# A change to a kernel

A Trainium2 kernel in Tile. Each change is traced through the code before it is run; then its result is given, and at the end why.

## The inputs

From the reference program:

~~~python
kernel_name = 'mk_gps_d2_gnn_r8_40cd40'
~~~

The reference program's inputs, by name, type and shape:

~~~text
x: float32 [1250, 512]
src: int32 [40000]
dst: int32 [40000]
edge_attr_8: float32 [40000, 8]
L0_gnn_Wq: float32 [512, 512]
L0_gnn_bq: float32 [512]
L0_gnn_Wk: float32 [512, 512]
L0_gnn_bk: float32 [512]
L0_gnn_Wv: float32 [512, 512]
L0_gnn_bv: float32 [512]
L0_gnn_Wo: float32 [512, 512]
L0_gnn_bo: float32 [512]
L0_gnn_ln_att_g: float32 [512]
L0_gnn_ln_att_b: float32 [512]
L0_gnn_ln_ff_g: float32 [512]
L0_gnn_ln_ff_b: float32 [512]
L0_gnn_W1: float32 [1024, 512]
L0_gnn_b1: float32 [1024]
L0_gnn_W2: float32 [512, 1024]
L0_gnn_b2: float32 [512]
L0_mix_Wq: float32 [512, 8, 64]
L0_mix_bq: float32 [8, 64]
L0_mix_Wk: float32 [512, 8, 64]
L0_mix_bk: float32 [8, 64]
L0_mix_Wv: float32 [512, 8, 64]
L0_mix_bv: float32 [8, 64]
L0_mix_Wo: float32 [8, 64, 512]
L0_mix_bo: float32 [512]
L0_mix_ln1_scale: float32 [512]
L0_mix_ln1_bias: float32 [512]
L0_mix_W1: float32 [512, 256]
L0_mix_b1: float32 [256]
L0_mix_W2: float32 [256, 512]
L0_mix_b2: float32 [512]
L0_mix_ln2_scale: float32 [512]
L0_mix_ln2_bias: float32 [512]
L0_ffn_ln_g: float32 [512]
L0_ffn_ln_b: float32 [512]
L0_ffn_Wq: float32 [512, 512]
L0_ffn_Wk: float32 [512, 512]
L0_ffn_Wv: float32 [512, 512]
L0_ffn_Wo: float32 [512, 512]
L0_ffn_qn_g: float32 [64]
L0_ffn_kn_g: float32 [64]
L0_ffn_gate_W: float32 [512, 8]
L0_ffn_gate_b: float32 [8]
L0_ffn_W1: float32 [8, 512, 256]
L0_ffn_b1: float32 [8, 256]
L0_ffn_W2: float32 [8, 256, 512]
L0_ffn_b2: float32 [8, 512]
L1_gnn_W_gcn: float32 [512, 512]
L1_gnn_b_gcn: float32 [512]
L1_gnn_W_dense: float32 [512, 512]
L1_gnn_b_dense: float32 [512]
L1_mix_w_qkv: float32 [1536, 512]
L1_mix_w_proj: float32 [512, 512]
L1_mix_b_proj: float32 [512]
L1_mix_w_q: float32 [8, 64]
L1_mix_w_k: float32 [8, 64]
L1_ffn_w_q: float32 [512, 512]
L1_ffn_keys: float32 [8, 256, 2, 32]
L1_ffn_weight_down_embed: float32 [8192, 512]
L1_ffn_weight_up_embed: float32 [8192, 512]
~~~

## The kernel

This version passes the check below. Parts that the changes do not touch are left out, as marked.

~~~python
import math
from contextlib import ExitStack
import numpy as np
import concourse.bass as bass
import concourse.tile as tile
from concourse import mybir
from concourse.masks import make_identity
from concourse._compat import with_exitstack
F32 = mybir.dt.float32
BF16 = mybir.dt.bfloat16
I32 = mybir.dt.int32
U32 = mybir.dt.uint32
AF = mybir.ActivationFunctionType
OP = mybir.AluOpType
AX = mybir.AxisListType
PSUM = bass.MemoryType.PSUM
DRAM = bass.MemoryType.DRAM
SYNC = mybir.DependencyInfo(mybir.DependencyClass.Sync, mybir.DependencyReason.DATA)
P = 128
N = 1250
NP = 1280
NT = NP // P
TAIL = N - (NT - 1) * P
C = 512
KC = C // P
H = 8
D = C // H
E = 40000
EF = E // P
EC = EF + 1
EREM = E - EF * P
B = 3
# ... lines 33 to 41 stand in the diff
CHUNKS = ((0, 512), (512, 512), (1024, 256))
GROUPS = ((0, 4), (4, 4), (8, 2))
NEXP = 8
TOPK = 16
NKEYS = 256
HG = 32
COLS = {}
# ... lines 49 to 55 left out
MIX_ROWS = ("mix_bk", "mix_bv", "mix_bo", "ln1_s", "ln1_b", "mix_b2", "ln2_s", "ln2_b")
# ... lines 57 to 59 left out
def tile_gps_layers(ctx: ExitStack, tc: tile.TileContext, a, out):
    nc = tc.nc
    const = ctx.enter_context(tc.tile_pool(name="const", bufs=1))
    s_psum = ctx.enter_context(ExitStack())
    psum = s_psum.enter_context(tc.tile_pool(name="psum", bufs=1, space=PSUM))
    dram = ctx.enter_context(tc.tile_pool(name="dram", bufs=1, space=DRAM))
    def ps_mm(shape=(P, 512), name="mm"):
        return psum.tile(list(shape), F32, tag="mm", bufs=3, name=name)
    def ps_pairs(name):
# ... lines 69 to 74 stand in the diff
    nc.vector.memset(ones, 1.0)
    diff = const.tile([P, P], F32, name="diff")
    nc.gpsimd.iota(diff, pattern=[[1, P]], base=0, channel_multiplier=-1,
                   allow_small_or_imprecise_dtypes=True)
    spread = const.tile([H, KC, P], F32, name="spread")
    for m in range(KC):
        for e in range(2):
            nc.vector.tensor_copy(spread[:, m, e * D:(e + 1) * D],
                                  ident[:H, 2 * m + e:2 * m + e + 1].to_broadcast([H, D]))
    own_head = const.tile([P, KC, H], F32, name="own_head")
    nc.gpsimd.memset(own_head, 0.0)
    for m in range(KC):
        for e in range(2):
            nc.gpsimd.memset(own_head[e * D:(e + 1) * D, m, 2 * m + e:2 * m + e + 1], 1.0)
    to_head = const.tile([P, H], F32, name="to_head")
    nc.gpsimd.memset(to_head, 0.0)
    for g in range(P // HG):
        nc.vector.tensor_copy(to_head[g * HG:g * HG + H], ident[g * HG:g * HG + H, g * HG:g * HG + H])
# ... lines 93 to 97 left out
        c0 = COLS[name][0] + j
        return cols[p0:p1, c0:c0 + n]
    def rows_bc(pool, src, n, width=C, name="rows", eng=nc.sync):
        t = pool.tile([P, n, width], F32, name=name)
        eng.dma_start(t.rearrange("p r c -> p (r c)"),
                          bass.AP(tensor=src.tensor, offset=src.offset, ap=[[0, P], [1, n * width]]))
        return t
    def load_w(pool, name, kc, n, tag="w", bufs=None, eng=nc.sync):
        t = pool.tile([P, kc, n], F32, tag=tag, name=name, bufs=bufs)
        eng.dma_start(t, a[name].rearrange("(c p) o -> p c o", p=P))
        return t
# ... lines 109 to 133 left out
    def transposed(dst, tiles, t, gain=None, shift=None):
        ps = ps_tr((P, KC, P))
        for c in range(KC):
            nc.tensor.transpose(ps[:, c, :], tiles[:, c * P:(c + 1) * P], ident)
        to = dst[:, :, t * P:(t + 1) * P]
# ... lines 139 to 141 left out
            for c in range(KC):
                nc.vector.tensor_scalar(to[:, c, :], ps[:, c, :], col(gain, c), col(shift, c),
                                        op0=OP.mult, op1=OP.add)
    def mm(ps, pairs):
        for i, (l, r) in enumerate(pairs):
            nc.tensor.matmul(ps, lhsT=l, rhs=r, start=i == 0, stop=i == len(pairs) - 1)
    def node_mm(ps, xT, t, w, n0=0, n1=C):
# ... lines 149 to 179 stand in the diff
        nc.scalar.dma_start(t[:, :EF], src[0:EF * P].rearrange(
            "(p j) k -> p j k" if width > 1 else "(p j) -> p j", j=EF))
        tail = src[EF * P:E]
        nc.scalar.dma_start(t[:EREM, EF] if width > 1 else t[:EREM, EF:EC],
                          tail if width > 1 else tail[:, None])
        return t
    src_i = edge_column("src_i", a["src"], 1, I32, 0)
    dst_i = edge_column("dst_i", a["dst"], 1, I32, 0)
    wgt = edge_column("wgt", a["edge_attr_8"], H, F32, -BIG)
    spare_i = pe.tile([P, G + 1], I32, name="spare_i")
    nc.gpsimd.iota(spare_i, pattern=[[P, G + 1]], base=NKEY, channel_multiplier=1)
    spare = pe.tile([P, G + 1], F32, name="spare")
    nc.vector.tensor_copy(spare, spare_i)
    key = pe.tile([P, EC], F32, name="key")
# ... lines 194 to 200 stand in the diff
    nc.vector.tensor_tensor(keyrel[:, :whole].rearrange("p (s g) -> p s g", g=G),
                            key[:, :whole].rearrange("p (s g) -> p s g", g=G),
                            spare[:, None, :G].to_broadcast([P, EC // G, G]), op=OP.subtract)
    if whole < EC:
        nc.vector.tensor_tensor(keyrel[:, whole:], key[:, whole:], spare[:, :EC - whole], op=OP.subtract)
    for c0 in range(0, EC, P):
        cn = min(P, EC - c0)
        ps = ps_tr((P, P))
        nc.tensor.transpose(ps[:cn, :], key[:, c0:c0 + cn], ident)
        kt = ptmp.tile([P, P], F32, tag="kt", name="kt", bufs=2)
        nc.vector.tensor_copy(kt[:cn], ps[:cn, :])
        nc.scalar.dma_start(key_d[c0:c0 + cn, :], kt[:cn])
    mx = pe.tile([P, H], F32, name="mx")
    nc.vector.tensor_reduce(mx, wgt.rearrange("p j h -> p h j"), axis=AX.X, op=OP.max)
    ps = ps_tr((P, P))
    nc.tensor.transpose(ps[:H, :], mx, ident)
    mxt = pe.tile([H, 1], F32, name="mxt")
    nc.vector.tensor_reduce(mxt, ps[:H, :], axis=AX.X, op=OP.max)
    ps = ps_tr((P, P))
    nc.tensor.matmul(ps[:, :H], lhsT=mxt[:, 0:1].to_broadcast([H, P]), rhs=ident[:H, :H],
                     start=True, stop=True)
    nc.vector.tensor_scalar(mx, ps[:, :H], -1.0, WSHIFT, op0=OP.mult, op1=OP.add)
    nc.vector.tensor_tensor(wgt, wgt, mx[:, None, :].to_broadcast([P, EC, H]), op=OP.add)
    nc.scalar.activation(wgt, wgt, AF.Exp)
    w3 = pe.tile([P, EC, W3], BF16, name="w3")
    nc.gpsimd.memset(w3, 0.0)
    nc.gpsimd.memset(w3[:, :, H:H + 1], 1.0)
    for i in range(3):
        part = w3[:, :, i * CH:i * CH + H]
# ... lines 230 to 232 left out
    upto = pe.tile([P, B, P], BF16, name="upto")
    nc.vector.memset(upto, 1.0)
    nc.vector.tensor_scalar(upto[:, B - 1, :], diff, 0.0, None, op0=OP.is_le)
    s_tmp.close()
    pew = s_edge.enter_context(tc.tile_pool(name="edgew", bufs=2, side="right"))
    scattered = []
    def scatter_edges():
# ... lines 240 to 246 stand in the diff
        def add_pairs(acc, eq, n, weights, start):
            for k in range(n):
                nc.tensor.matmul(acc[:, k, :], lhsT=eq[:, k * P:(k + 1) * P], rhs=weights,
                                 start=start and k == 0, stop=True, skip_group_check=True)
        def own(acc, kr, k0, c0, g, cnt, fresh):
            for c in range(g):
                n = (c + 1) * P
                eq = pew.tile([P, B * P], BF16, name="eq", bufs=3)
                nc.vector.scalar_tensor_tensor(
                    eq[:, :n], kr[:, k0 * P:k0 * P + n], key[:, c0 + c:c0 + c + 1],
                    upto[:, B - 1 - c:, :].rearrange("p c x -> p (c x)"), op0=OP.is_equal, op1=OP.mult,
                    accum_out=cnt[:, c:c + 1])
                add_pairs(acc, eq, c + 1, w3[:, c0 + c, :], fresh and c == 0)
        def across(acc, kr, k0, n, c0, g, weights, cnt, fresh):
            for c in range(g):
                eq = pew.tile([P, B * P], BF16, name="eqx", bufs=3)
                nc.vector.tensor_scalar(eq[:, :n * P], kr[:, k0 * P:(k0 + n) * P],
                                        key[:, c0 + c:c0 + c + 1], None, op0=OP.is_equal, op1=OP.add,
                                        accum_out=cnt[:, c:c + 1])
                add_pairs(acc, eq, n, weights(c), fresh and c == 0)
        def scatter(acc, cnt, c0, g, place):
            tot = pew.tile([P, B, CH], F32, name="tot", bufs=NB)
# ... lines 269 to 271 left out
            nc.vector.scalar_tensor_tensor(row[:, :g], cnt[:, :g], 1.0, keyrel[:, c0:c0 + g],
# ... lines 273 to 276 left out
            for c in range(g):
                st = nc.gpsimd.indirect_dma_start(
                    out=adj, out_offset=bass.IndirectOffsetOnAxis(ap=idx[:, c:c + 1], axis=0),
                    in_=tot[:, c, :], in_offset=None, compute_op=OP.add)
                for x in cur + near:
                    tc.declare_no_dep(st.ins, x.ins, reason="rows of a batch and of the one next to it differ")
                for x in (scattered[-2] if len(scattered) > 1 else []):
                    tc.add_manual_dep(st.ins, x.ins.name, SYNC, reason="rows of batches may agree")
# ... lines 285 to 287 left out
        for c0 in range(0, EC, G):
            g = min(B, EC - c0)
            o0 = c0 + g
            og = min(B, EC - o0)
            n0 = o0 + og
            ng = min(B, EC - n0)
            kr = load_keys(c0)
            acc = even or ps_pairs("even")
            cnt = pew.tile([P, B], F32, name="cnte")
            own(acc, kr, 0, c0, g, cnt, even is None)
# ... lines 298 to 300 left out
            scatter(acc, cnt, c0, g, 0)
            even = None
            if og:
                odd = ps_pairs("odd")
                own(odd, kr, g, o0, og, cnts[:, 1], True)
                if ng:
                    wx = pew.tile([P, B, W3], BF16, name="wx")
                    nc.vector.scalar_tensor_tensor(
                        wx[:, :og], cnts[:, 0, :og, None].to_broadcast([P, og, W3]), 0.0,
# ... lines 310 to 312 left out
                cnt = pew.tile([P, B], F32, name="cnto")
                nc.vector.tensor_reduce(cnt[:, :og], cnts[:, :3 if ng else 2, :og].rearrange("p k c -> p c k"),
                                        axis=AX.X, op=OP.add)
                scatter(odd, cnt, o0, og, B)
            yield
    edges = scatter_edges()
    def pump(n):
        for _ in range(n):
            next(edges, None)
    with tc.tile_pool(name="mix", bufs=1) as pm, tc.tile_pool(name="mixw", bufs=2) as pw:
        nc.vector.memset(xn[:, NT - 1, :], 0.0)
# ... lines 324 to 332 stand in the diff
        def load_x(t):
            x_t = pw.tile([P, C], F32, tag="x_t", name="x_t")
            if t == NT - 1:
                nc.vector.memset(x_t, 0.0)
                nc.sync.dma_start(x_t[:TAIL], a["x"][t * P:N, :])
            else:
                nc.sync.dma_start(x_t, a["x"][t * P:(t + 1) * P, :])
            return x_t
        for t in range(NT):
            norm(pw, xn[:, t, :], xn[:, t, :], 1e-5, "ln0")
            transposed(xnT, xn[:, t, :], t)
        pump(1)
        eps = 1e-3
        bqe = pm.tile([P, KC], F32, name="bqe")
# ... lines 347 to 349 left out
        kp = pm.tile([P, NT, C], F32, tag="b", name="kp")
        va = pm.tile([P, NT, H, D + 1], F32, tag="c", name="va")
        nc.gpsimd.memset(va[:, :, :, D:D + 1], 1.0)
        for t in range(NT):
            ps = ps_mm()
            node_mm(ps, xnT, t, wk)
# ... lines 356 to 358 left out
            node_mm(ps, xnT, t, wv)
            nc.vector.tensor_tensor(va[:, t, :, :D], ps.rearrange("p (h d) -> p h d", h=H),
                                    row("mix_bv").rearrange("p (h d) -> p h d", h=H), op=OP.add)
            pump(1)
        kv = pm.tile([P, KC, 2, D + 1], F32, name="kv")
        nc.gpsimd.memset(kv, 0.0)
        for j in range(KC):
            ps = ps_mm((P, 2, D + 1), name="kvps")
            for t in range(NT):
                n = TAIL if t == NT - 1 else P
                nc.tensor.matmul(ps, lhsT=kp[:n, t, j * P:(j + 1) * P], rhs=va[:n, t, 2 * j:2 * j + 2, :],
                                 start=t == 0, stop=t == NT - 1)
            nc.any.tensor_copy(kv[:D, j, 0, :], ps[:D, 0, :])
            nc.any.tensor_copy(kv[D:, j, 1, :], ps[D:, 1, :])
            pump(1)
        wq = load_w(pm, "L0_mix_Wq", KC, C, bufs=2)
        qpT = pm.tile([P, KC, NP], F32, tag="c", name="qpT")
        for c0, cn in CHUNKS:
# ... lines 377 to 382 left out
        wo = load_w(pm, "L0_mix_Wo", KC, C, bufs=2)
        w1 = load_w(pm, "L0_mix_W1", KC, 256, bufs=2)
        b2b = rows_bc(pm, a["gnn_rows"][2:3], 1, name="gnn_b2")[:, 0, :]
        nc.vector.tensor_tensor(b2b, row("ln2_b"), b2b, op=OP.add)
        h = pm.tile([P, NT, C], F32, tag="b", name="h")
        hT = pm.tile([P, KC, NP], F32, tag="a", name="hT")
        for t in range(NT):
            tc0 = slice(t * P, (t + 1) * P)
            at = pw.tile([P, H, D], F32, tag="at", name="at")
            rden = pw.tile([P, H], F32, tag="rden", name="rden")
            for i in range(2):
                ps = ps_mm((P, 4, D + 1), name="num")
# ... lines 395 to 397 left out
                nc.vector.reciprocal(rden[:, 4 * i:4 * i + 4], ps[:, :, D])
                nc.vector.tensor_tensor(at[:, 4 * i:4 * i + 4, :], ps[:, :, :D],
                                        rden[:, 4 * i:4 * i + 4, None].to_broadcast([P, 4, D]), op=OP.mult)
# ... lines 401 to 403 left out
            node_mm(ps, aT, 0, wo)
            nc.vector.tensor_tensor(h[:, t, :], ps, xn[:, t, :], op=OP.add)
# ... lines 406 to 409 left out
        w2 = load_w(pm, "L0_mix_W2", 2, C, bufs=2)
        hid = pm.tile([P, 2, NP], F32, tag="c", name="hid")
        for c0, cn in CHUNKS:
# ... lines 413 to 417 left out
        for t in range(NT):
            x_t = load_x(t)
            ps = ps_mm()
            node_mm(ps, hid, t, w2)
            f = pw.tile([P, C], F32, tag="f", name="f")
            nc.vector.tensor_tensor(f, ps, h[:, t, :], op=OP.add)
            nc.vector.tensor_tensor(f, f, row("mix_b2"), op=OP.add)
            norm_affine(pw, f, f, 1e-6, row("ln2_s"), b2b, "ln2")
            nc.vector.tensor_tensor(f, f, x_t, op=OP.add)
            nc.sync.dma_start(xm_d[t * P:(t + 1) * P, :], f)
            pump(1)
    def half(e):
# ... lines 430 to 435 stand in the diff
        gbv = rows_bc(pq, a["gnn_rows"][0:2], 2, name="gbv")
        wk = load_w(pq, "gnn_WkT", KC, C, bufs=3)
        wq = load_w(pq, "gnn_WqT", KC, C, bufs=3)
        wv = load_w(pq, "gnn_WvT", KC, C, bufs=3)
        zT = pq.tile([P, KC, NP], F32, name="zT", bufs=1)
        for t in range(NT):
            z = pq.tile([P, C], F32, tag="z", name="z")
            norm(pq, z, xn[:, t, :], 1e-5, "lnz")
            transposed(zT, z, t, "att_g", "att_b")
            xb = pq.tile([P, C], F32, tag="xb", name="xb")
            nc.vector.tensor_tensor(xb, xn[:, t, :], gbv[:, 1, :], op=OP.add)
            nc.scalar.dma_start(xb_d[t * P:(t + 1) * P, :], xb)
        for c0, cn in CHUNKS:
            for m in range(KC):
                ps = ps_mm()
                chan_mm(ps[:, :cn], wk, m, zT, c0, cn)
                nc.vector.tensor_scalar(kT[:, m, c0:c0 + cn], ps[:, :cn], col("gnn_bk", m), None, op0=OP.add)
                ps = ps_mm()
                chan_mm(ps[:, :cn], wq, m, zT, c0, cn)
                qs = pq.tile([P, 512], F32, tag="qs", name="qs", bufs=3)
                nc.scalar.activation(qs[:, :cn], ps[:, :cn], AF.Identity, bias=col("gnn_bq", m))
                nc.sync.dma_start(q_d[:, m, c0:c0 + cn], qs[:, :cn])
# ... lines 458 to 464 stand in the diff
        wg = load_w(pq, "gcn_WgT", KC, C, bufs=3)
        wd = load_w(pq, "L1_gnn_W_dense", KC, C, bufs=3)
        wqn = load_w(pq, "l1_Wq", KC, C, bufs=3)
        for m in range(KC):
            ps = ps_mm()
            mm(ps, [(wg[:, c, m * P:(m + 1) * P], wd[:, c, :]) for c in range(KC)])
            qs = pq.tile([P, 512], F32, tag="qs", name="qs", bufs=3)
            nc.scalar.copy(qs, ps)
            nc.sync.dma_start(wgd_d[:, m, :], qs)
            pump(1)
        ps = ps_mm()
        mm(ps, [(col("gcn_b", c).to_broadcast([P, P]), wd[:, c, :]) for c in range(KC)])
# ... lines 477 to 479 left out
        nc.sync.dma_start(bsum_d, qs)
        bd = pq.tile([P, KC, H], F32, name="bd")
        nc.vector.tensor_tensor(bd, own_head, col("l1_wq", 0, 4)[:, :, None].to_broadcast([P, KC, H]), op=OP.mult)
        ps = ps_tr((P, KC, H))
        for m in range(KC):
            mm(ps[:, m, :], [(wqn[:, c, m * P:(m + 1) * P], bd[:, c, :]) for c in range(KC)])
        nc.scalar.copy(fold_q[:, :, :H], ps)
        pump(EC)
# ... lines 488 to 513 stand in the diff
            nc.vector.tensor_scalar(tiles[t][2], cnt, 0.0, -BIG, op0=OP.is_equal, op1=OP.mult)
        def score(t, m):
# ... lines 516 to 521 stand in the diff
            scores[t, m] = sc
        def maxima(t, m):
# ... lines 524 to 532 stand in the diff
            scores[t, m] = exs, low
        def exponentials(t, m):
            exs, low = scores[t, m]
            for e in range(2):
                nc.scalar.activation(exs[e], exs[e], AF.Exp, bias=low[:, e:e + 1], scale=-1.0)
        def weigh(t, m):
            sl, den = tiles[t][0], tiles[t][3]
            exs = scores.pop((t, m))[0]
            for e in range(2):
                hd = 2 * m + e
                nc.vector.scalar_tensor_tensor(exs[e], exs[e], 1.0, sl[:, :, hd], op0=OP.mult, op1=OP.mult,
                                               accum_out=den[:, hd:hd + 1])
            weights[t, m] = exs
        def turn(t, m, e):
            wT = pw.tile([P, NT, P], F32, tag="wT", name="wT", bufs=3)
# ... lines 548 to 563 stand in the diff
            if m == 0:
                tiles[t].append(pw.tile([P, KC, P], F32, tag="attT", name="attT"))
            nc.scalar.copy(tiles[t][4][:, m, :], av[:, 0, :])
        def divisors(t):
            den = tiles[t][3]
            nc.vector.scalar_tensor_tensor(den, den, 0.0, den, op0=OP.is_equal, op1=OP.add)
            nc.vector.reciprocal(den, den)
            ps = ps_one()
            nc.tensor.transpose(ps[:H, 0, :], den, ident)
# ... lines 573 to 575 left out
        def spread_divisors(t):
# ... lines 577 to 579 left out
            bs = pa.tile([P, KC, P], F32, name="bs")
            nc.scalar.copy(bs, ps)
            tiles[t].append(bs)
        def divide(t):
            attT, rd, bs = tiles.pop(t)[4:]
            nc.vector.tensor_tensor(attT, attT, bs, op=OP.mult)
            nc.sync.dma_start(att_d[:, :, t * P:(t + 1) * P], attT)
# ... lines 587 to 591 left out
        with tc.manual_schedule(engines={nc.tensor.engine, nc.vector.engine, nc.scalar.engine}):
            mark(0, count(0))
            score(*steps[0])
            for i in range(n + 4):
                now, last, turned, gone, done = (stage(i, b) for b in range(5))
# ... lines 597 to 603 left out
                if turned:
                    turn(*turned, 1)
                    av = values(*turned)
                if nxt:
                    score(*nxt)
                if now:
                    exponentials(*now)
                    if now[1] == KC - 1 and now[0] + 1 < NT:
                        cnt = count(now[0] + 1)
                if turned:
                    keep(*turned, av)
# ... lines 615 to 617 left out
                if now and now[1] == KC - 1 and now[0] + 1 < NT:
                    mark(now[0] + 1, cnt)
# ... lines 620 to 624 left out
    psum = s_psum.enter_context(tc.tile_pool(name="psum2", bufs=1, space=PSUM))
    def ps_acc(shape=(P, 512), name="acc"):
        return psum.tile(list(shape), F32, tag="acc", bufs=2, name=name)
    X = ctx.enter_context(tc.tile_pool(name="X", bufs=1)).tile([P, NT, C], F32, name="X")
    s_y = ctx.enter_context(ExitStack())
    yT = s_y.enter_context(tc.tile_pool(name="fy", bufs=1)).tile([P, KC, NP], F32, name="yT")
    s_fw = s_y.enter_context(ExitStack())
    pfw = s_fw.enter_context(tc.tile_pool(name="fw", bufs=1, side="right"))
# ... lines 633 to 663 left out
    with tc.tile_pool(name="gff", bufs=1) as pf, tc.tile_pool(name="gffw", bufs=2) as pw:
        zT = pf.tile([P, KC, NP], F32, name="zT2")
        wo = load_w(pf, "gnn_WoT", KC, C)
        inputs, zs = {}, {}
        def fetch(t):
            attT = pw.tile([P, KC, P], F32, tag="attT", name="attT", bufs=5)
            nc.sync.dma_start(attT, att_d[:, :, t * P:(t + 1) * P])
            xb = pw.tile([P, C], F32, tag="xb", name="xb", bufs=5)
            nc.sync.dma_start(xb, xb_d[t * P:(t + 1) * P, :])
            inputs[t] = attT, xb
        def fetch_xm(t):
            inputs[t] = pw.tile([P, C], F32, tag="xm", name="xm")
            nc.sync.dma_start(inputs[t], xm_d[t * P:(t + 1) * P, :])
        def first_layer(c, m):
# ... lines 678 to 681 left out
            chan_mm(ps[:, :cn], w1, m, zT, c0, cn)
# ... lines 683 to 685 left out
        w1 = load_w(pf, "gnn_W1T", KC, 1024, tag="w1")
        hTs, early = {}, {}
        with tc.manual_schedule(engines={nc.tensor.engine, nc.vector.engine, nc.scalar.engine}):
            for t in range(NT + 2):
                if t < NT:
                    attT, xb = inputs.pop(t)
                    ps = ps_mm()
                    node_mm(ps, attT, 0, wo)
# ... lines 694 to 698 left out
                    nc.scalar.activation(zs[t], X[:, t, :], AF.Identity, scale=r[:, 0:1], bias=r[:, 1:2])
                if t == 3:
                    w2 = load_w(pf, "gnn_W2T", 8, C, tag="w2")
                if t > 1:
# ... lines 703 to 705 left out
                    for c in range(KC):
                        nc.tensor.transpose(ps[:, c, :], z[:, c * P:(c + 1) * P], ident)
                    to = zT[:, :, x * P:(x + 1) * P]
                    for c in range(KC):
                        if c % 2:
                            nc.scalar.activation(to[:, c, :], ps[:, c, :], AF.Identity, scale=col("ff_g", c),
# ... lines 712 to 718 left out
            fw = [load_w(pfw, f"L0_ffn_W{x}", KC, C, tag="fw" + x) for x in "kqvo"]
            fetch_xm(0)
            fetch_xm(1)
            for c, (c0, cn) in enumerate(CHUNKS):
                n = cn // P
                for k, t in enumerate(range(c0 // P, c0 // P + n)):
# ... lines 725 to 728 left out
                    node_mm(ps, hTs[c], k, w2)
# ... lines 730 to 737 left out
                    if t == 6:
                        h0 = pfw.tile([P, KC, P], F32, name="h0")
                        ps = ps_tr((P, KC, P))
                        for m in range(KC):
                            nc.tensor.transpose(ps[:, m, :], z[:, m * P:(m + 1) * P], ident)
# ... lines 743 to 747 left out
    s_mw = ctx.enter_context(ExitStack())
    pmw = s_mw.enter_context(tc.tile_pool(name="moe0", bufs=2))
    with (tc.tile_pool(name="fatt", bufs=1) as pf, tc.tile_pool(name="fattw", bufs=2) as pw,
          tc.tile_pool(name="fpsum", bufs=1, space=PSUM) as psum):
        wk, wq, wv, wo = fw
        gains = pf.tile([P, 2], F32, name="gains")
        for x, name in enumerate(("kn_g", "qn_g")):
            g0 = COLS[name][0]
            for e in range(2):
                nc.sync.dma_start(gains[half(e), x:x + 1], a["cols"][:D, g0:g0 + 1])
# ... lines 758 to 761 left out
        gb = rows_bc(pmw, a["L0_ffn_gate_b"], 1, NEXP, name="gb")
# ... lines 763 to 770 left out
        cmask = pf.tile([P, NP], BF16, name="cmask")
        nc.vector.memset(cmask, 0.0)
        nc.vector.tensor_scalar(cmask[:, NP - P:], diff, 0.0, -BIG, op0=OP.is_gt, op1=OP.mult)
        kT = pf.tile([P, KC, NP], F32, name="fkT")
        va = pf.tile([P, NT, C], F32, name="fva")
        prep, tiles, scores, weights = {}, {}, {}, {}
# ... lines 777 to 780 left out
        def hx(t):
            z = prep[t]["z"]
            ps = ps_one("hx")
            for c in range(KC):
                nc.tensor.transpose(ps[:, c, :], z[:, c * P:(c + 1) * P], ident)
            h = prep[t]["h"] = pw.tile([P, KC, P], F32, tag="h", name="h")
            for c in range(KC):
                if c < 2:
                    nc.scalar.activation(h[:, c, :], ps[:, c, :], AF.Identity, scale=col("hx_g", c),
# ... lines 790 to 793 left out
        def projected(t, w):
            ps = ps_one("mm")
            node_mm(flat(ps), prep[t]["h"], 0, w)
# ... lines 797 to 812 left out
        def unit_scales(t):
# ... lines 814 to 821 left out
            nc.vector.tensor_tensor(kq, kq, r[:, :, None].to_broadcast([P, 2 * H, D]), op=OP.mult)
        def turn_heads(t):
            qt = pw.tile([P, KC, P], F32, tag="qt", name="qt")
            kq = prep.pop(t)["kq"]
            for x, to in ((0, kT[:, :, t * P:(t + 1) * P]), (1, qt)):
                ps = ps_one("ut")
                for m in range(KC):
                    nc.tensor.transpose(ps[:, m, :], kq[:, x, m * P:(m + 1) * P], ident)
                nc.scalar.activation(to, ps, AF.Copy, scale=gains[:, x:x + 1])
            tiles[t] = {"q": qt}
        def blocks(t):
            return [(d0, min(512, (t + 1) * P - d0)) for d0 in range(0, (t + 1) * P, 512)]
        def score(t, m):
            scores[t, m] = []
            for d0, dn in blocks(t):
                sc = [flat(ps_one("sc")) for _ in range(2)]
                for e in range(2):
                    nc.tensor.matmul(sc[e][:, :dn], lhsT=tiles[t]["q"][half(e), m, :],
                                     rhs=kT[half(e), m, d0:d0 + dn], start=True, stop=True)
                scores[t, m].append(sc)
        def maxima(t, m):
            n = (t + 1) * P
            sc, nb = scores.pop((t, m)), len(blocks(t))
# ... lines 845 to 847 left out
            exs = [pw.tile([P, NP], F32, tag="ex", name="ex", bufs=4) for _ in range(2)]
            for k, (d0, dn) in enumerate(blocks(t)):
                for e in range(2):
                    nc.vector.tensor_tensor_reduce(
                        out=exs[e][:, d0:d0 + dn], in0=sc[k][e][:, :dn], in1=cmask[:, NP - n + d0:NP - n + d0 + dn],
                        scale=-0.125, scalar=-LOWEST, op0=OP.add, op1=OP.min, accum_out=low[:, e, k:k + 1])
# ... lines 854 to 860 left out
        def exponentials(t, m):
            n = (t + 1) * P
            exs, low = scores.pop((t, m))
            for e in range(2):
                hd = 2 * m + e
                nc.scalar.activation(exs[e][:, :n], exs[e][:, :n], AF.Exp, bias=low[:, e:e + 1], scale=-1.0,
                                     accum_out=tiles[t]["den"][:, hd:hd + 1])
            weights[t, m] = exs
        def turn(t, m, e):
            wT = pw.tile([P, NT, P], F32, tag="wT", name="wT", bufs=3)
            for d0 in range(0, t + 1, 4):
                dn = min(4, t + 1 - d0)
                ps = ps_one()
                for k in range(dn):
                    nc.tensor.transpose(ps[:, k, :], weights[t, m][e][:, (d0 + k) * P:(d0 + k + 1) * P], ident)
                if e:
                    nc.vector.tensor_copy(wT[:, d0:d0 + dn, :], ps[:, :dn])
                else:
                    nc.scalar.copy(wT[:, d0:d0 + dn, :], ps[:, :dn])
            weights[t, m][e] = wT
        def values(t, m):
            turned = weights.pop((t, m))
            av = ps_one("av")
            for d in range(t + 1):
                for e in range(2):
                    hd = 2 * m + e
                    nc.tensor.matmul(av[half(e), 0, :], lhsT=va[:, d, hd * D:(hd + 1) * D], rhs=turned[e][:, d, :],
# ... lines 888 to 890 left out
            nc.scalar.copy(tiles[t]["att"][:, m, :], av[:, 0, :])
        def divisors(t):
# ... lines 893 to 895 left out
            nc.tensor.transpose(ps[:H, 0, :], den, ident)
# ... lines 897 to 920 left out
        with tc.manual_schedule(engines={nc.tensor.engine, nc.vector.engine, nc.scalar.engine}):
            prep[0] = {"h": h0}
            for i in range(-6, len(steps) + 4):
# ... lines 924 to 939 left out
                if due[1] is not None:
                    heads(due[1], 0, wk)
                if due[2] is not None:
                    heads(due[2], 1, wq)
                if due[3] is not None:
                    ps = projected(due[3], wv)
                    nc.scalar.copy(va[:, due[3], :], ps)
# ... lines 947 to 963 left out
    psum = s_psum.enter_context(tc.tile_pool(name="psum3", bufs=1, space=PSUM))
    def ps_big(shape=(P, 512), name="mm"):
        return psum.tile(list(shape), F32, tag="mm", bufs=4, name=name)
    s_l1 = ctx.enter_context(ExitStack())
    pl = s_l1.enter_context(tc.tile_pool(name="l1", bufs=1, side="right"))
    s_lt = ctx.enter_context(ExitStack())
    plt = s_lt.enter_context(tc.tile_pool(name="l1t", bufs=1, side="right"))
    s_moe = ctx.enter_context(ExitStack())
    pf = s_moe.enter_context(tc.tile_pool(name="moe", bufs=1))
    pw = s_moe.enter_context(tc.tile_pool(name="moew", bufs=2))
# ... lines 974 to 980 left out
    xT = pl.tile([P, KC, NP], F32, name="l1xT")
# ... lines 982 to 987 left out
    def load_adjacency(k):
        adjT[k] = pl.tile([P, NT, 2 * P], F32, tag="adjT", name="adjT", bufs=2)
        nc.sync.dma_start(adjT[k], cnt_d[:, 2 * k * P:2 * (k + 1) * P].rearrange("(t p) d -> p t d", p=P))
    def add_loops(k):
        for x in range(2):
            own = adjT[k][:, 2 * k + x, x * P:(x + 1) * P]
            nc.gpsimd.tensor_tensor(own, own, ident, op=OP.add)
    degs = plt.tile([P, NP], F32, name="degs")
    nc.sync.dma_start(degs, deg_d)
    experts[1] = load_expert(1)
    wkn = load_w(plt, "l1_Wk", KC, C, tag="wkn")
    wqt = load_w(pl, "l1_WqT", KC, C, tag="wqt")
    wkt = load_w(plt, "l1_WkT", KC, C, tag="wkt")
    wvn = load_w(plt, "l1_Wv", KC, C, tag="wvn")
    wpt = load_w(plt, "l1_WpT", KC, C, tag="wpt")
    load_adjacency(0)
    load_adjacency(1)
    nc.sync.dma_start(bsum, bsum_d)
# ... lines 1006 to 1014 left out
        ps = ps_big(name="lg")
# ... lines 1016 to 1019 left out
        for g, (c0, cn) in enumerate(CHUNKS):
            nc.scalar.copy(lgT[g * HG:(g + 1) * HG, :cn], ps[g * HG:(g + 1) * HG, :cn])
    def gates():
        ps = ps_tr((P, 4, GR))
        for j in range(4):
            nc.tensor.transpose(ps[:, j, :], lgT[:, j * P:(j + 1) * P], ident[:GR, :GR])
        own = gate[:, :, :NEXP]
        nc.vector.tensor_tensor(
            own.rearrange("p (g j) e -> p j g e", j=4), ps.rearrange("p j (g h) -> p j g h", h=HG)[:, :, :, :NEXP],
            gb[:, None, :, :].to_broadcast([P, 4, len(CHUNKS), NEXP]), op=OP.add)
        gr = pf.tile([P, len(CHUNKS) * KC], F32, name="gr")
        of_all = gr[:, :, None].to_broadcast([P, len(CHUNKS) * KC, NEXP])
# ... lines 1032 to 1037 left out
    def outer_biases():
        for g, (c0, cn) in enumerate(CHUNKS):
            ps = ps_tr((P, P))
            nc.tensor.transpose(ps, gate[:, 4 * g:4 * g + 4, :].rearrange("p j h -> p (j h)"), ident)
# ... lines 1042 to 1057 left out
    def expert_out(e, hT, c0, t):
        ps = ps_big()
        node_mm(ps, hT, t - c0 // P, experts[e][1])
# ... lines 1061 to 1063 left out
    def degrees():
        ps = ps_tr((P, NT))
# ... lines 1066 to 1072 left out
        ps = ps_big(name="degr")
        for g, (c0, cn) in enumerate(CHUNKS):
            for t in tiles_of(c0, cn):
                nc.tensor.matmul(ps[g * HG:(g + 1) * HG, t * P - c0:(t + 1) * P - c0],
                                 lhsT=dcol[:, t:t + 1].to_broadcast([P, HG]), rhs=ident, start=True, stop=True)
        for g, (c0, cn) in enumerate(CHUNKS):
            p = slice(g * HG, (g + 1) * HG)
            nc.scalar.activation(drow[p, :cn], ps[p, :cn], AF.Copy, scale=D ** -0.5)
# ... lines 1081 to 1087 left out
    def norm_chunk(c0, cn):
# ... lines 1089 to 1094 left out
        for k, t in enumerate(tiles_of(c0, cn)):
            nc.scalar.activation(xs[:, t, :], X[:, t, :], AF.Identity, scale=r[:, k:k + 1], bias=b[:, k:k + 1])
    def turn_chunk(c0, cn):
        for t in tiles_of(c0, cn):
            ps = ps_tr((P, KC, P))
            for c in range(KC):
                nc.tensor.transpose(ps[:, c, :], xs[:, t, c * P:(c + 1) * P], ident)
# ... lines 1102 to 1111 left out
        ps = agT[k, m]
# ... lines 1113 to 1120 left out
        ps = ps_big(name="vec")
# ... lines 1122 to 1125 left out
        ps = ps_tr((P, KC, H))
# ... lines 1127 to 1220 left out
    for i, (e, (c0, cn)) in enumerate(parts):
# ... lines 1222 to 1271 left out
    ps = matvec(wkn, padded[1])
# ... lines 1273 to 1278 left out
    conv_out(0, psum.tile([P, 512], F32, tag="sim", bufs=2, name="conv"))
# ... lines 1280 to 1282 left out
    conv_out(1, psum.tile([P, 512], F32, tag="sim", bufs=2, name="conv"))
# ... lines 1284 to 1295 left out
        ps = ps_big()
# ... lines 1297 to 1303 left out
    pw = ctx.enter_context(tc.tile_pool(name="peerw", bufs=2))
# ... lines 1305 to 1319 left out
        w = pw.tile([P, 1], F32, tag="pw", name="pw")
        nc.vector.tensor_scalar_add(w, mv[:, 1:2], 1e-5)
        s = pw.tile([P, 1], F32, tag="ps", name="ps")
# ... lines 1323 to 1334 left out
    def turn_norm(t):
        z = work[t].pop("z")
        ps = ps_tr((P, KC, P))
        for c in range(KC):
            nc.tensor.transpose(ps[:, c, :], z[:, c * P:(c + 1) * P], ident)
        zT = work[t]["zT"] = pw.tile([P, KC, P], F32, tag="zT", name="zT", bufs=1)
        nc.scalar.copy(zT, ps)
    def queries(t):
        zT = work[t].pop("zT")
        ps = ps_big((P, KC, P))
# ... lines 1345 to 1347 left out
        nc.scalar.activation(qT, ps, AF.Copy, scale=qscale)
# ... lines 1349 to 1361 left out
        ps = ps_tr((P, NKEYS), name="act")
# ... lines 1363 to 1372 left out
        for hd in range(H):
# ... lines 1374 to 1388 left out
    def sums(t):
# ... lines 1390 to 1392 left out
        sc = work[t]["sc"] = pw.tile([P, H, TOPK * TOPK], F32, tag="sc", name="sc")
# ... lines 1394 to 1404 left out
    def exponentials(t):
        sc, nm = work[t]["sc"], work[t]["nm"]
        ex = work[t]["ex"] = pw.tile([P, H, NKEYS], F32, tag="ex", name="ex")
        for hd in range(H):
            nc.scalar.activation(ex[:, hd], sc[:, hd], AF.Exp, bias=nm[:, hd:hd + 1])
    def take_out(t):
        sc, top = work[t]["sc"], work[t]["top"]
# ... lines 1412 to 1428 left out
    def rest_exponentials(t):
        sc, nm = work[t]["sc"], work[t].pop("nm")
        for hd in range(H):
            nc.scalar.activation(sc[:, hd], sc[:, hd], AF.Exp, bias=nm[:, hd:hd + 1])
    def weights(t):
        sc, ex, den, g = (work[t].pop(k) for k in ("sc", "ex", "den", "g"))
        nc.gpsimd.tensor_tensor(ex, ex, sc, op=OP.subtract)
# ... lines 1436 to 1440 left out
    def turned(x):
        ps = ps_tr((P, 2, P))
# ... lines 1443 to 1446 left out
        ps = turned(work[t].pop("w"))
# ... lines 1448 to 1450 left out
        ps = ps_big(name="up")
# ... lines 1452 to 1460 left out
    def last_weights(t):
        sc, ex, den = (work[t].pop(k) for k in ("sc", "ex", "den"))
        ps = ps_tr((P, 2, P), name="wsum")
        for hd in range(H):
# ... lines 1465 to 1557 left out
    ps = turned(work[t].pop("g"))
# ... lines 1559 to 1566 left out
def laid_out(i):
# ... lines 1568 to 1571 left out
    def half(x):
        y = np.zeros((P, 1), np.float32)
        y[:D, 0] = x
        return y
# ... lines 1576 to 1625 left out
~~~

## The check

Each version is built for the chip and then run in the instruction-level simulator with its race detector on. The run must end, and the outputs must be finite and agree with the reference within bounds. A version can fail by a data race, a semaphore race, a deadlock, NaN or inf, wrong values, a read of memory that it has not written, or a refusal by the build. The simulator fills memory that was never written with NaN and refuses most reads of bytes that still belong to an earlier tile. Tile gives a tile its slot at its first write; tiles of one tag take their slots in the order in which the code first writes them, while other ready work may be reordered; a deadlock over slots is found when the kernel is built.

## Change 1, to the kernel above

~~~diff
--- before.py
+++ after.py
@@ -33,9 +33,9 @@
 G = 2 * B
 W3 = 3 * (H + 1)
 CH = H + 1
-NKEY = NP * NP
+NKEY = N * N
 NB = -(-EC // B)
-NROW = NKEY + (G + 1) * P
+NROW = -(-(NKEY + (G + 1) * P) // P) * P
 BIG = 1.0e30
 LOWEST = -3.0e38
 WSHIFT = 40.0
@@ -69,6 +69,34 @@
         return psum.tile([P, B, W3], F32, tag=name, bufs=2 if name == "even" else 1, name=name)
     def ps_tr(shape=(P, 512), name="tr"):
         return psum.tile(list(shape), F32, tag="tr", bufs=2, name=name)
+    adj = dram.tile([NROW, CH], F32, name="adj")
+    key_d = dram.tile([EC, P], F32, name="key_d")
+    cnt_d = dram.tile([NP, NP], F32, name="cnt_d")
+    q_d = dram.tile([P, KC, NP], F32, name="q_d")
+    xm_d = dram.tile([NP, C], F32, name="xm_d")
+    xb_d = dram.tile([NP, C], F32, name="xb_d")
+    att_d = dram.tile([P, KC, NP], F32, name="att_d")
+    deg_d = dram.tile([P, NP], F32, name="deg_d")
+    wgd_d = dram.tile([P, KC, C], F32, name="wgd_d")
+    bsum_d = dram.tile([P, C], F32, name="bsum_d")
+    s_xn = ctx.enter_context(ExitStack())
+    pxn = s_xn.enter_context(tc.tile_pool(name="xn", bufs=1, side="right"))
+    xn = pxn.tile([P, NT, C], F32, tag="xn", name="xn")
+    s_edge = ctx.enter_context(ExitStack())
+    pe = s_edge.enter_context(tc.tile_pool(name="edge", bufs=1, side="right"))
+    zrow = pe.tile([P, 1800], F32, name="zrow")
+    nc.vector.memset(zrow, 0.0)
+    adj_p = adj.rearrange("(p r) c -> p (r c)", p=P)
+    rows = NROW * CH // P // 1800
+    for z0 in range(0, rows, 16):
+        zn = min(16, rows - z0)
+        nc.sync.dma_start(adj_p[:, z0 * 1800:(z0 + zn) * 1800].rearrange("p (a f) -> p a f", f=1800),
+                          zrow[:, None, :].to_broadcast([P, zn, 1800]))
+    if NROW * CH // P > rows * 1800:
+        nc.sync.dma_start(adj_p[:, rows * 1800:], zrow[:, :NROW * CH // P - rows * 1800])
+    nc.gpsimd.dma_start(cnt_d[:, N:].rearrange("(t p) d -> p t d", p=P),
+                        zrow[:, None, :NP - N].to_broadcast([P, NT, NP - N]))
+    nc.gpsimd.dma_start(deg_d[:, N:], zrow[:, :NP - N])
     ident = const.tile([P, P], F32, name="ident")
     make_identity(nc, ident)
     ones = const.tile([P, P], F32, name="ones")
@@ -149,31 +177,8 @@
         mm(ps, [(xT[:, c, t * P:(t + 1) * P], w[:, c, n0:n1]) for c in range(xT.shape[1])])
     def chan_mm(ps, w, m, xT, c0, cn):
         mm(ps, [(w[:, c, m * P:(m + 1) * P], xT[:, c, c0:c0 + cn]) for c in range(xT.shape[1])])
-    adj = dram.tile([NROW, CH], F32, name="adj")
-    key_d = dram.tile([EC, P], F32, name="key_d")
-    cnt_d = dram.tile([NP, NP], F32, name="cnt_d")
-    q_d = dram.tile([P, KC, NP], F32, name="q_d")
-    xm_d = dram.tile([NP, C], F32, name="xm_d")
-    xb_d = dram.tile([NP, C], F32, name="xb_d")
-    att_d = dram.tile([P, KC, NP], F32, name="att_d")
-    deg_d = dram.tile([P, NP], F32, name="deg_d")
-    wgd_d = dram.tile([P, KC, C], F32, name="wgd_d")
-    bsum_d = dram.tile([P, C], F32, name="bsum_d")
-    s_xn = ctx.enter_context(ExitStack())
-    pxn = s_xn.enter_context(tc.tile_pool(name="xn", bufs=1, side="right"))
-    xn = pxn.tile([P, NT, C], F32, tag="xn", name="xn")
-    s_edge = ctx.enter_context(ExitStack())
-    pe = s_edge.enter_context(tc.tile_pool(name="edge", bufs=1, side="right"))
     s_tmp = ctx.enter_context(ExitStack())
     ptmp = s_tmp.enter_context(tc.tile_pool(name="edgetmp", bufs=1, side="right"))
-    zrow = pe.tile([P, 1800], F32, name="zrow")
-    nc.gpsimd.memset(zrow, 0.0)
-    adj_p = adj[0:NKEY, :].rearrange("(p r) c -> p (r c)", p=P)
-    step = 16 * 1800
-    for z0 in range(0, NKEY * CH // P, step):
-        nc.sync.dma_start(adj_p[:, z0:z0 + step].rearrange("p (a f) -> p a f", f=1800),
-                            zrow[:, None, :].to_broadcast([P, 16, 1800]))
-    nc.sync.dma_start(adj[NKEY:NROW, :].rearrange("(p r) c -> p (r c)", p=P), zrow[:, :(G + 1) * CH])
     def edge_column(name, src, width, dt, fill):
         t = ptmp.tile([P, EC, width] if width > 1 else [P, EC], dt, name=name)
         nc.vector.memset(t[:, EF], fill) if width > 1 else nc.vector.memset(t[:, EF:EC], fill)
@@ -194,7 +199,7 @@
     dstf = pe.tile([P, EC], F32, name="dstf")
     nc.vector.tensor_copy(dstf, dst_i)
     nc.vector.tensor_copy(key, src_i)
-    nc.vector.scalar_tensor_tensor(key, key, float(NP), dstf, op0=OP.mult, op1=OP.add)
+    nc.vector.scalar_tensor_tensor(key, key, float(N), dstf, op0=OP.mult, op1=OP.add)
     nc.vector.tensor_copy(key[EREM:, EF:EC], spare[EREM:, G:G + 1])
     keyrel = dstf
     whole = EC // G * G
@@ -240,7 +245,7 @@
         def load_keys(c0):
             cn = min(G + B, EC - c0)
             kr = pew.tile([P, (G + B) * P], F32, name="kr")
-            queue = nc.scalar if c0 == 0 else nc.sync
+            queue = nc.scalar if c0 < 2 * G else nc.sync
             queue.dma_start(kr[:, :cn * P],
                             bass.AP(tensor=key_d.tensor, offset=key_d.offset + c0 * P, ap=[[0, P], [1, cn * P]]))
             return kr
@@ -324,9 +329,9 @@
         for t in range(NT):
             n = TAIL if t == NT - 1 else P
             nc.scalar.dma_start(xn[:n, t, :], a["x"][t * P:t * P + n, :])
-        wk = load_w(pm, "L0_mix_Wk", KC, C, bufs=2, eng=nc.scalar)
-        wv = load_w(pm, "L0_mix_Wv", KC, C, bufs=2, eng=nc.scalar)
-        rows = rows_bc(pm, a["mix_rows"], len(MIX_ROWS), name="mixrows", eng=nc.scalar)
+        wk = load_w(pm, "L0_mix_Wk", KC, C, bufs=2)
+        wv = load_w(pm, "L0_mix_Wv", KC, C, bufs=2)
+        rows = rows_bc(pm, a["mix_rows"], len(MIX_ROWS), name="mixrows")
         def row(name):
             return rows[:, MIX_ROWS.index(name), :]
         xnT = pm.tile([P, KC, NP], F32, tag="a", name="xnT")
@@ -430,6 +435,8 @@
         return slice(e * D, (e + 1) * D)
     s_gkv = ctx.enter_context(ExitStack())
     pg = s_gkv.enter_context(tc.tile_pool(name="gkv", bufs=1))
+    def key_tile(t):
+        return (N - P if t == NT - 1 else t * P), (TAIL if t == NT - 2 else P)
     kT = pg.tile([P, KC, NP], F32, name="kT")
     va = pg.tile([P, NT, C], F32, name="gva")
     with tc.tile_pool(name="gqkv", bufs=2) as pq:
@@ -458,7 +465,8 @@
                 pump(1)
         for t in range(NT):
             ps = ps_mm()
-            node_mm(ps, zT, t, wv)
+            k0 = key_tile(t)[0]
+            mm(ps, [(zT[:, c, k0:k0 + P], wv[:, c, :]) for c in range(KC)])
             nc.vector.tensor_tensor(va[:, t, :], ps, gbv[:, 0, :], op=OP.add)
             pump(1)
         brow = rows_bc(pq, a["l1_rows"], len(L1_ROWS), name="l1rows")
@@ -488,26 +496,28 @@
     s_edge.close()
     s_xn.close()
     s_psum.close()
-    adj_v = adj[0:NKEY, :].rearrange("(s d) c -> s (d c)", d=NP)
+    adj_v = adj[0:NKEY, :].rearrange("(s d) c -> s (d c)", d=N)
     with (tc.tile_pool(name="gatt", bufs=1) as pa, tc.tile_pool(name="gattw", bufs=2) as pw,
           tc.tile_pool(name="gpsum", bufs=1, space=PSUM) as psum):
         tiles, scores, weights = {}, {}, {}
         def ps_one():
             return psum.tile([P, KC, P], F32, tag="one", bufs=2, name="one")
         def load_tile(t):
-            sl = pw.tile([P, NP, CH], F32, tag="slab", name="slab")
-            ld = nc.sync.dma_start(sl.rearrange("p d c -> p (d c)"), adj_v[t * P:(t + 1) * P, :])
+            sl, r = pw.tile([P, N, CH], F32, tag="slab", name="slab"), TAIL if t == NT - 1 else P
+            if r < P:
+                nc.gpsimd.memset(sl[r // 32 * 32:], 0.0)
+            ld = nc.sync.dma_start(sl[:r].rearrange("p d c -> p (d c)"), adj_v[t * P:t * P + r, :])
             for x in scattered[-2] + scattered[-1]:
                 tc.add_manual_dep(ld.ins, x.ins.name, SYNC, reason="all edges are in")
             q = pw.tile([P, KC, P], F32, tag="q", name="q")
             nc.sync.dma_start(q, q_d[:, :, t * P:(t + 1) * P])
             tiles[t] = [sl, q]
         def count(t):
-            cnt = pa.tile([P, NP], F32, name="cnt")
+            cnt = pa.tile([P, N], F32, name="cnt")
             nc.scalar.copy(cnt, tiles[t][0][:, :, H])
-            nc.sync.dma_start(cnt_d[t * P:(t + 1) * P, :], cnt)
-            nc.gpsimd.dma_start(deg_d, cnt, **({"accum_op": OP.add} if t else {}))
-            none = pw.tile([P, NP], BF16, tag="none", name="none")
+            nc.sync.dma_start(cnt_d[t * P:(t + 1) * P, :N], cnt)
+            nc.gpsimd.dma_start(deg_d[:, :N], cnt, **({"accum_op": OP.add} if t else {}))
+            none = pw.tile([P, N], BF16, tag="none", name="none")
             tiles[t] += [none, pw.tile([P, H], F32, tag="den", name="den")]
             return cnt
         def mark(t, cnt):
@@ -516,6 +526,7 @@
             q = tiles[t][1]
             sc = [psum.tile([P, 3 * 512], F32, tag="sc", bufs=2, name="sc") for _ in range(2)]
             for d0, dn in CHUNKS:
+                dn = min(dn, N - d0)
                 for e in range(2):
                     nc.tensor.matmul(sc[e][:, d0:d0 + dn], lhsT=q[half(e), m, :], rhs=kT[half(e), m, d0:d0 + dn],
                                      start=True, stop=True)
@@ -524,9 +535,9 @@
             none, sc, exs = tiles[t][2], scores.pop((t, m)), []
             low = pw.tile([P, 2], F32, tag="low", name="low")
             for e in range(2):
-                ex = pw.tile([P, NP], F32, tag="ex", name="ex", bufs=6)
+                ex = pw.tile([P, N], F32, tag="ex", name="ex", bufs=6)
                 nc.vector.tensor_tensor_reduce(
-                    out=ex, in0=sc[e][:, :NP], in1=none, scale=-0.125, scalar=-LOWEST,
+                    out=ex, in0=sc[e][:, :N], in1=none, scale=-0.125, scalar=-LOWEST,
                     op0=OP.add, op1=OP.min, accum_out=low[:, e:e + 1])
                 exs.append(ex)
             nc.vector.scalar_tensor_tensor(low, low, 0.01 * BIG, low, op0=OP.is_lt, op1=OP.mult)
@@ -548,16 +559,18 @@
             for d0, dn in GROUPS:
                 ps = ps_one()
                 for k in range(dn):
-                    nc.tensor.transpose(ps[:, k, :], weights[t, m][e][:, (d0 + k) * P:(d0 + k + 1) * P], ident)
+                    k0 = key_tile(d0 + k)[0]
+                    nc.tensor.transpose(ps[:, k, :], weights[t, m][e][:, k0:k0 + P], ident)
                 nc.scalar.copy(wT[:, d0:d0 + dn, :], ps[:, :dn])
             weights[t, m][e] = wT
         def values(t, m):
             turned = weights.pop((t, m))
             av = ps_one()
             for d in range(NT):
+                r = key_tile(d)[1]
                 for e in range(2):
                     hd = 2 * m + e
-                    nc.tensor.matmul(av[half(e), 0, :], lhsT=va[:, d, hd * D:(hd + 1) * D], rhs=turned[e][:, d, :],
+                    nc.tensor.matmul(av[half(e), 0, :], lhsT=va[:r, d, hd * D:(hd + 1) * D], rhs=turned[e][:r, d, :],
                                      start=d == 0, stop=d == NT - 1)
             return av
         def keep(t, m, av):
~~~

### Trace

1. Hunks in order.
- Constants: `NKEY` becomes 1250·1250 = 1,562,500; `NROW` rounds 1,563,396 up to 1,563,520 = 12,215·128.
- DRAM tiles and pools `xn`, `edge` move up; `zrow` is zeroed on VectorE; the zeroing of `adj` is rewritten; new GpSimd DMAs write `cnt_d[:, N:]` and `deg_d[:, N:]`.
- The old block is removed.
- `key = src·N + dst`.
- `load_keys`: ScalarE queue for `c0 < 12`.
- `wk`, `wv`, `rows` move to `nc.sync`.
- New `key_tile(t)`; `va` tile t is built from `zT[:, c, k0:k0+P]`.
- `adj_v` has d = N; `slab`, `cnt`, `none`, `ex` narrow to N; tail slab memset and partial load; `cnt_d`, `deg_d` writes go to `:N`.
- `score` clips `dn`; `maxima` reads `:N`; `turn` uses `k0`; `values` contracts over `r` partitions.

2. Is all of `adj` zeroed? Each partition holds 12,215·9 = 109,935 elements, so `rows` = 61. The loop runs z0 = 0, 16, 32 with zn = 16, and z0 = 48 with zn = 13, ending at 109,800. The remainder DMA writes 135 elements from `zrow[:, :135]`. Scatter rows reach at most the spare rows: `NKEY` + 6·128 + 127 = 1,563,395 < `NROW`. Coverage is complete, and the scatters write the same DRAM tile through tracked patterns with no `declare_no_dep` against these DMAs.

3. Names used by the moved block: `dram`, `ctx`, `tc` exist above it, and `zrow` needs nothing else. The right-side pools still open in the order `xn`, `edge`, `edgetmp`. `nc.vector.memset(zrow, 0.0)` precedes `nc.vector.memset(ones, 1.0)`, a different tile. The removed block carried no manual dependency, so no wait leaves with it.

4. The two new padding DMAs. `cnt_d[:, N:]` viewed as `p t d` is [128, 10, 30], and the source broadcast has the same shape. The Trainium skill, "DMA: Bandwidth & Descriptors", allows a source to repeat but wants each destination element named once; here each of the 1280·30 elements is named once. The transfer has 1280 runs of 120 bytes. `deg_d[:, N:]` is [128, 30]. Both are float32 to float32. `count` writes columns `:N` only, so the regions are disjoint, and the full reads `adjT` from `cnt_d` and `degs` from `deg_d` find every column written.

5. Keys. The largest key is 1249·1250 + 1249 = 1,562,499 < `NKEY`, exact in fp32 below 2^24, and no real key meets a spare row. `adj_v` row s holds destinations 0..1249 of source s, matching `src·N + dst`.

6. Queue changes. `kr` reads `key_d`, a DRAM tile written by `nc.scalar.dma_start`; the dependence goes by tile, not by queue, for c0 = 0, 6 (ScalarE) and 12 onward (Sync). `wk`, `wv` of tag `w` with `bufs=2` are still written in code order, and both slots are free at that time. Nothing that they wait on sits later in the Sync queue, so no cycle forms.

7. `key_tile`. t = 0..7 gives (128t, 128); t = 8 gives (1024, 98); t = 9 gives (1122, 128). Tile 8 contributes keys 1024..1121 and tile 9 keys 1122..1249: no gap, no overlap. `va[:, 8]` row p is key 1024 + p, and `va[:, 9]` row p is key 1122 + p, read from `zT` columns 1122..1249, all written by `transposed`. In `turn`, group (8, 2) transposes `ex[:, 1024:1152]` and `ex[:, 1122:1250]`, both inside width 1250. Partition p of `wT[:, 9]` is key 1122 + p, which agrees with `va`.

8. `values`. For d = 8 the matmul takes `va[:98]` and `turned[e][:98]`, both from partition 0; for the others 128. The output `av[half(e), 0, :]` is unchanged, `start` falls on d = 0 for each half, and the halves lie in different quadrants. K = 98 rounds to the full array, the same row tile as the neighbours, so the accumulation over 1250 keys stands.

9. `score`. d0 = 0 and 512 keep dn = 512; d0 = 1024 gives dn = 226, columns 1024..1249 in the third bank. `maxima` reads `sc[e][:, :N]`, exactly the written columns. `none`, `ex`, `cnt` and `sl[:, :, hd]` all have width 1250.

10. Tail slab. TAIL = 1250 − 1152 = 98. For t = 9, `r // 32 * 32` = 96, so the memset covers partitions 96..127, a start on a quadrant edge with 32 partitions, in SBUF, which GpSimd may write. Each partition holds 11,250 contiguous elements. The DMA then writes partitions 0..97 from `adj_v[1152:1250]`, the last rows of `adj_v`. Do the memset and the DMA race on partitions 96, 97? Both write tile `sl` through ordinary patterns, memset first in code, so Tile records the write-after-write. Every partition of the slab is written before `count` and `weigh` read it.

11. Can the memset deadlock the GpSimd queue? It needs the `slab` slot of tile 7, freed by `count(7)` on ScalarE and `weigh(7, 3)` on VectorE. Its neighbours are the `deg_d` DMAs. The call site of `load_tile` is among the left-out lines. The worst placement puts the memset ahead of the `deg_d` DMA of `count(8)`. That DMA holds `cnt` (one slot), needed by `count(9)`, which itself needs slab 9. `count(8)` needs the DMA of `count(7)` done; in the loop `count(now+1)` for tile 8 comes at step (7, 3), a whole tile after `count(7)`. A cycle needs the memset queued before the DMA of `count(7)` or an earlier one that tile 7's work depends on. GpSimd is not in the `manual_schedule` set, and Tile grants the slot at the first write, so a blocked memset lets ready DMAs pass. The Sync queue already carried the same slot wait ahead of the `cnt_d` stores; the added wait depends on the same releases only.

12. Padded query rows 98..127 of tile 9. The slab is 0, `cnt` is 0, `none` is −BIG, `low` is reset to 0 by the `is_lt` line, the exponentials are 0, `den` is 0, and `divisors` turns it into 1. These values equal what the zero rows 1250..1279 of the old `adj` gave. `cnt_d` rows 1250..1279 receive zeros, and `deg_d` adds zeros.

13. The dropped key columns 1250..1279 were masked before and added nothing to `den` or the minimum of a row with edges. Space shrinks: a slab falls from 46,080 to 45,000 bytes per partition, and DRAM `adj` is smaller.

14. Weighing. No traced access reads unwritten bytes, goes out of bounds or lacks an order. The riskiest new access is the tail slab, closed by `nc.gpsimd.memset(sl[r // 32 * 32:], 0.0)` ahead of the load of `sl[:r]`, with the padding columns closed by the two GpSimd DMAs from `zrow`. A residual risk lies in a build check on the new shapes or the slot wait of the memset. The version is expected to pass.

Verdict before the run: it passes the check (chance of passing: 77 in 100).

### Result

The version passed the check. It also gave the right result on a Trainium2 chip.

## Why change 1 passed

A near version read memory that it had not written, or went out of bounds:

~~~text
RuntimeError: Attempt to read data for psum tensor one_7063 (id: 281) accessed memory that's potentially conflicting with
  - one_7051 (line 501, id: 279)
~~~

From that version to this one:

~~~diff
--- before.py
+++ after.py
@@ -436,4 +436,6 @@
     s_gkv = ctx.enter_context(ExitStack())
     pg = s_gkv.enter_context(tc.tile_pool(name="gkv", bufs=1))
+    def key_tile(t):
+        return (N - P if t == NT - 1 else t * P), (TAIL if t == NT - 2 else P)
     kT = pg.tile([P, KC, NP], F32, name="kT")
     va = pg.tile([P, NT, C], F32, name="gva")
@@ -464,5 +466,6 @@
         for t in range(NT):
             ps = ps_mm()
-            node_mm(ps, zT, t, wv)
+            k0 = key_tile(t)[0]
+            mm(ps, [(zT[:, c, k0:k0 + P], wv[:, c, :]) for c in range(KC)])
             nc.vector.tensor_tensor(va[:, t, :], ps, gbv[:, 0, :], op=OP.add)
             pump(1)
@@ -557,6 +560,6 @@
                 ps = ps_one()
                 for k in range(dn):
-                    r = min(P, N - (d0 + k) * P)
-                    nc.tensor.transpose(ps[:r, k, :], weights[t, m][e][:, (d0 + k) * P:(d0 + k) * P + r], ident)
+                    k0 = key_tile(d0 + k)[0]
+                    nc.tensor.transpose(ps[:, k, :], weights[t, m][e][:, k0:k0 + P], ident)
                 nc.scalar.copy(wT[:, d0:d0 + dn, :], ps[:, :dn])
             weights[t, m][e] = wT
@@ -565,5 +568,5 @@
             av = ps_one()
             for d in range(NT):
-                r = min(P, N - d * P)
+                r = key_tile(d)[1]
                 for e in range(2):
                     hd = 2 * m + e
~~~

The change narrows `ex` from 1280 to 1250 columns, so the last key tile no longer fills 128 columns: keys 1152..1249 are 98. The weak place is `turn`, where `nc.scalar.copy(wT[:, d0:d0 + dn, :], ps[:, :dn])` reads all 128 partitions of every block of a fresh PSUM tile of tag `one`.

The near version transposed into `ps[:r, k, :]` with `r = min(P, N - (d0 + k) * P)`. In group (8, 2), tile 9 gave r = 98, so partitions 98..127 of `ps[:, 1, :]` stayed unwritten and still belonged to an earlier tile of that tag. The message names two tiles `one`, `one_7063` and `one_7051`; it does not name the instruction, but the transpose is the only differing line that changes which bytes of a tile `one` are written, and that copy is the only reader of its `ps`. The rule is the simulator's: most reads of bytes that still belong to an earlier tile are refused, as this copy's was. The stale rows fed no matmul there, since `values` took `[:r]`; no run of that version on a chip is shown.

Here `key_tile(9)[0]` = 1122 makes the transpose read `ex[:, 1122:1250]` and write all of `ps[:, k, :]`. The overlap, keys 1122..1151, is counted once because `key_tile(8)[1]` = 98 cuts tile 8 to keys 1024..1121. `va` tile 9 is built from `zT[:, c, k0:k0 + P]`, so its rows match.

The trace in hindsight. The forecast was right. Steps 7 and 8 decided it: both transposes of group (8, 2) are 128 columns wide, and the keys are covered once. Step 7 checked the source bounds but did not state that the full width keeps the copy out of `ps` from reading unwritten partitions, and step 14 ranked the tail slab above it. Step 11 rested on the left-out call site of `load_tile`; the row tile claim for 98 partitions in step 8 was a guess. The pass settles the doubts of step 14: the build accepted the shapes and found no slot deadlock.

To carry over. When a tile is narrowed so that its last block is partial, compare the partitions that each transpose writes into a recycled PSUM tile with those that the copy out of it reads. If the last block is shifted back to stay full, check that the overlap is cut from its neighbour and that the other matmul operand uses the same offset.
